# A change to a kernel

A Trainium2 kernel in raw Bass. Each change is traced through the code before it is run; then its result is given, and at the end why.

## The inputs

From the reference program:

~~~python
kernel_name = 'mk_adj_resnorm_d4_adj_r2_2de0ff'
~~~

The reference program's inputs, by name, type and shape:

~~~text
x: float32 [8, 1024, 128]
adj: float32 [1024, 1024]
L0_gnn_W: float32 [128, 128]
L0_gnn_b_lin: float32 [128]
L0_gnn_b: float32 [128]
L1_gnn_W1: float32 [128, 256]
L1_gnn_W2: float32 [256, 512]
L1_gnn_W3: float32 [512, 128]
L2_gnn_W1: float32 [256, 128]
L2_gnn_b1: float32 [256]
L2_gnn_g1: float32 [256]
L2_gnn_be1: float32 [256]
L2_gnn_W2: float32 [128, 256]
L2_gnn_b2: float32 [128]
L2_gnn_g2: float32 [128]
L2_gnn_be2: float32 [128]
L3_gnn_W: float32 [128, 384]
~~~

## The kernel

This version passes the check below. Parts that the changes do not touch are left out, as marked.

~~~python
from contextlib import ExitStack
import concourse.bass as bass
import concourse.mybir as mybir
F32 = mybir.dt.float32
F32R = mybir.dt.float32r
BF16 = mybir.dt.bfloat16
ALU = mybir.AluOpType
ACT = mybir.ActivationFunctionType
AX = mybir.AxisListType
P = 128
NB = 8
N = 1024
NT = N // P
C = 128
BANK = 512
HALVES = N // BANK
BC = NT * C
# ... lines 18 to 20 left out
def as_f32(ap):
    return ap.bitcast(F32)
class Mem:
# ... lines 24 to 27 left out
    def ps(self, name, shape, dt=F32):
        return self.ctx.enter_context(self.nc.psum_tensor(f"{self.tag}_{name}", shape, dt))
# ... lines 30 to 33 left out
def setup(nc, x, adj, keep):
    with ExitStack() as ctx:
# ... lines 36 to 46 left out
        def _(sp):
            for t in range(NT):
                sp.dma_start(a_f[:, t, :], adj[t * P:(t + 1) * P, :]).then_inc(adj_in[t], 16)
# ... lines 50 to 52 left out
            sp.wait_ge(x_in, 16 * NB)
        @block.gpsimd
        def _(pool):
            nc.gpsimd.memset(keep.ident[:], 0.0).then_inc(zeroed, 1)
# ... lines 57 to 60 left out
        def _(dve):
            dve.wait_ge(ident_done, 1)
            nc.vector.tensor_copy(keep.ident_b[:], keep.ident[:]).then_inc(ident_cast, 1)
            for t in range(NT):
                dve.wait_ge(adj_in[t], 16)
                nc.vector.tensor_tensor(a2[:, t, :], a_f[:, t, :], a_f[:, t, :], ALU.mult).then_inc(a2_done, 1)
                nc.vector.tensor_scalar(keep.neg_a[:, t, :], a_f[:, t, :], -1.0, None, ALU.mult).then_inc(a_done, 1)
# ... lines 68 to 79 left out
        def _(act):
            for mt in range(NT):
                act.wait_ge(tr_done, mt + 1)
                nc.scalar.copy(keep.a2t[:, mt, :], pt[:, mt % 4, :]).then_inc(ev_done, 1)
class RowNorm:
# ... lines 85 to 93 left out
    def wait_slot(self, eng, n):
        eng.wait_ge(self.normed, n + 1)
    def wait_done(self, eng, n):
        eng.wait_ge(self.normed, n + 3)
    def vector(self, nc, dve, y, n, slot):
        for t in range(self.width):
            nc.vector.bn_stats(self.stats[:, slot, t, :], y[:, t, :]).then_inc(self.own, 1)
        for t in range(self.width):
            dve.wait_ge(self.own, n * self.width + t + 1)
            dve.sem_inc(self.passed, 1)
            nc.vector.bn_aggr(self.mv[:, slot, t, :], self.stats[:, slot, t, :]).then_inc(self.mv_ready, 1)
# ... lines 105 to 110 left out
    def pool(self, nc, pool, y, out, n, slot):
# ... lines 112 to 114 left out
        nc.gpsimd.tensor_tensor(self.ve[:, slot, :], var, self.consts[:, 0, :], ALU.add).then_inc(self.pool_own, 1)
        nc.gpsimd.tensor_tensor(y, y, mean[:, :, None].broadcast_to(shape), ALU.subtract).then_inc(self.pool_own, 1)
        pool.wait_ge(self.pool_own, 2 + 3 * n + 2)
        nc.gpsimd.tensor_tensor(self.rstd[:, slot, :], self.ve[:, slot, :], self.consts[:, 1, :], ALU.pow).then_inc(self.pool_own, 1)
        pool.wait_ge(self.pool_own, 2 + 3 * n + 3)
        pool.sem_inc(self.pool_passed, 1)
        nc.gpsimd.tensor_tensor(out, y, self.rstd[:, slot, :, None].broadcast_to(shape), ALU.mult).then_inc(self.normed, 1)
def over_graphs(eng, ahead, behind, step):
    def where(b, par):
        def at(d):
            return (b + d, (par + d) % 2) if not isinstance(b, int) or 0 <= b + d < NB else None
# ... lines 126 to 135 left out
def walk(eng, steps, lead, tail, step):
    def where(b, par, first, last):
        def at(k):
            if k < 0:
                return None if first else (b - 1, 1 - par, k + steps)
            if k >= steps:
                return None if last else (b + 1, 1 - par, k - steps)
            return b, par, k
        return at
    def graph(b, par, first=False, last=False):
        for st in range(steps):
            step(where(b, par, first, last), st)
    for st in range(-lead, 0):
        step(where(0, 0, True, False), st)
    graph(0, 0, first=True)
    with eng.Fori(0, NB // 2 - 1) as r:
        graph(2 * r + 1, 1)
        graph(2 * r + 2, 0)
    graph(NB - 1, 1, last=True)
    for st in range(steps, steps + tail):
        step(where(NB - 1, 1, False, True), st)
# ... lines 157 to 165 stand in the diff
        bl = m.sb("bl", [P, 1])
        bo = m.sb("bo", [P, C])
        xc = m.sb("xc", [P, BC])
        xb = m.sb("xb", [P, 2, NT, C])
        xT = m.sb("xT", [P, N])
        hT = m.sb("hT", [P, N])
        hT_hi = [m.sb(f"hT_hi{k}", [P, N], F32R) for k in range(2)]
        hT_lo = [m.sb(f"hT_lo{k}", [P, N], F32R) for k in range(2)]
        h_n = [m.sb(f"h_n{k}", [P, NT, C]) for k in range(2)]
        t_s = m.sb("t_s", [P, 4, N])
        e_s = m.sb("e_s", [P, 4, N])
        rmin = m.sb("rmin", [P, STEPS])
        rsum, rinv = m.sb("rsum", [P, NT]), m.sb("rinv", [P, NT])
        et = [m.sb(f"et{k}", [P, NT, PW]) for k in range(2)]
        oT = m.sb("oT", [P, 2, PW])
        y = m.sb("y", [P, 2, 2, C])
# ... lines 182 to 193 stand in the diff
            eng.wait_ge(s[name], count + CREDIT.get(name, 0))
        def free(eng, name, use):
            eng.wait_ge(s[name], use + 1)
        @block.sync
        def _(sp):
            sp.dma_start(w_f[:], W).then_inc(w_in, 16)
            sp.dma_start(bl[:], b_lin.rearrange("(p o) -> p o", o=1)).then_inc(w_in, 16)
            sp.dma_start(bo[:], b_out.rearrange("(o c) -> o c", o=1).broadcast_to([P, C])).then_inc(w_in, 16)
        @block.tensor
        def _(pe):
            def prepare(b, par, j):
                kind, n = divmod(j, 2)
                if j == 0:
# ... lines 207 to 216 stand in the diff
                        last = nc.tensor.transpose(pX[:, cols], xc[:, (4 * n + t) * P:(4 * n + t + 1) * P], keep.ident[:])
                    elif kind == 2:
                        last = nc.tensor.transpose(pX[:, cols], hT[:, (4 * n + t) * P:(4 * n + t + 1) * P], keep.ident[:])
                if kind == 1:
                    last = nc.tensor.matmul(pX[:], w_f[:], xT[:, n * BANK:(n + 1) * BANK], start=True, stop=True)
                last.then_inc(s["x_ps"], 1)
            def turn(b, par, st):
                pe.wait_ge(s["e_done"], b * STEPS + st + 1)
                for k in range(2):
                    free(pe, f"et_done{k}", b * STEPS + st)
                    for j in range(4):
                        last = nc.tensor.transpose(pE[k][:, j * P:(j + 1) * P], e_s[:, st % 4, (4 * k + j) * P:(4 * k + j + 1) * P],
                                                   keep.ident[:])
# ... lines 230 to 236 stand in the diff
                    for n, (l, r) in enumerate(((hi, hi), (hi, lo), (lo, hi))):
                        last = nc.tensor.matmul(pS[st % 2][:, k, :], l[:, st * P:(st + 1) * P], r[:, k * BANK:(k + 1) * BANK],
                                                start=n == 0, stop=n == 2)
                last.then_inc(s["s_ps"], 1)
            def attend(b, par, ib, tiles):
                if 0 in tiles:
# ... lines 243 to 277 stand in the diff
        def _(act):
# ... lines 279 to 285 stand in the diff
                    nc.scalar.activation(hT[:, part], pX[:], ACT.Identity, bias=bl[:]).then_inc(s["hT_done"], 1)
                    act.wait_ge(s["hT_done"], b * HALVES + n + 1)
                    nc.scalar.copy(hT_hi[par][:, part], hT[:, part]).then_inc(s["hi_done"], 1)
                else:
                    nc.scalar.copy(h_n[par][:, 4 * n:4 * n + 4, :].rearrange("p t c -> p (t c)"), pX[:]).then_inc(s["x_left"], 1)
            def exponential(b, par, st):
                act.wait_ge(s["l_done"], b * STEPS + st + 1)
                nc.scalar.activation(e_s[:, st % 4, :], e_s[:, st % 4, :], ACT.Exp, bias=rmin[:, st:st + 1], scale=-1.0,
                                     accum_out=rsum[:, st:st + 1]).then_inc(s["e_done"], 1)
            def evacuate(b, par, st):
                if st % 2 == 0:
                    free(act, "v_ps", b * PAIRS + st // 2)
                for k in range(2):
                    done(act, f"et_ps{k}", b * STEPS + st + 1)
                    nc.scalar.copy(et[st // 2 % 2][:, 4 * k:4 * k + 4, (st % 2) * P:(st % 2 + 1) * P],
                                   pE[k][:].rearrange("p (j i) -> p j i", i=P)).then_inc(s[f"et_done{k}"], 1)
# ... lines 302 to 319 stand in the diff
        def _(pool):
            for name, n in CREDIT.items():
                for _ in range(n):
                    pool.sem_inc(s[name], 1)
            norm.pool_init(nc, pool)
# ... lines 325 to 331 stand in the diff
                pool.wait_ge(s["x_cur"], b + 1)
                if not first:
                    free(pool, "y_done", (b - 1) * PAIRS)
                nc.gpsimd.tensor_tensor(xb[:, par], xc[:].rearrange("p (t c) -> p t c", c=C),
                                        bo[:, None, :].broadcast_to([P, NT, C]), ALU.add).then_inc(s["xb_done"], 1)
            def step(at, st):
# ... lines 338 to 349 left out
        def _(dve):
            def prepare(b, par, j):
                kind, n = divmod(j, 2)
                if kind == 1:
                    part = slice(n * BANK, (n + 1) * BANK)
                    dve.wait_ge(s["hi_done"], b * HALVES + n + 1)
                    nc.vector.tensor_tensor(hT_lo[par][:, part], hT[:, part], as_f32(hT_hi[par][:, part]), ALU.subtract)\
                        .then_inc(s["x_left"], 1)
            def masked(b, par, st):
                done(dve, "s_ps", b * STEPS + st + 1)
                nc.vector.tensor_tensor(t_s[:, st % 4, :], pS[st % 2][:].rearrange("p a b -> p (a b)"), keep.neg_a[:, st, :],
                                        ALU.mult).then_inc(s["t_done"], 1)
            def no_edge(b, par, st):
                done(dve, "t_done", b * STEPS + st + 1)
                free(dve, "et_ps1", b * STEPS + st)
                nc.vector.tensor_scalar(e_s[:, st % 4, :], t_s[:, st % 4, :], 0.0, -NEG, ALU.is_equal, ALU.mult).then_inc(s["u_done"], 1)
            def row_min(b, par, st):
                dve.wait_ge(s["u_done"], b * STEPS + st + 1)
                dve.sem_inc(s["passed"], 1)
                nc.vector.tensor_tensor_reduce(out=e_s[:, st % 4, :], in0=e_s[:, st % 4, :], in1=t_s[:, st % 4, :],
                                               scale=1.0, scalar=3e38, op0=ALU.add, op1=ALU.min,
                                               accum_out=rmin[:, st:st + 1]).then_inc(s["l_done"], 1)
            def finish(b, par, ib):
                two = slice(2 * ib, 2 * ib + 2)
                nc.vector.reciprocal(rinv[:, two], rsum[:, two]).then_inc(s["rinv_done"], 1)
                dve.wait_ge(s["rinv_done"], b * PAIRS + ib + 1)
                done(dve, "o_ps", b * PAIRS + ib + 1)
                if ib == 0:
                    dve.wait_ge(s["xb_done"], b + 1)
# ... lines 379 to 401 stand in the diff
    def __init__(self, jobs):
        self.jobs = jobs
        self.index = {j: n for n, (j, _) in enumerate(jobs)}
        self.trip = {"p": len(jobs), "a": sum("a" in e for _, e in jobs), "d": sum("d" in e for _, e in jobs)}
    def bank(self, job):
        return self.index[job] % 8
# ... lines 408 to 410 left out
    def before(self, job, back=8):
        n = self.index[job] - back
        return self.jobs[n] if n >= 0 else None
def split_weights(nc, dve, pairs, sem):
    for n, (w, hi, lo) in enumerate(pairs):
        nc.vector.tensor_copy(hi, w).then_inc(sem, 1)
        dve.wait_ge(sem, 2 * n + 1)
        nc.vector.tensor_tensor(lo, w, as_f32(hi), ALU.subtract).then_inc(sem, 1)
def layer1(nc, W1, W2, W3, keep):
# ... lines 420 to 441 left out
    with ExitStack() as ctx:
# ... lines 443 to 447 left out
        n_hi, n_lo = ([m.sb(f"n_{k}{g}", [P, NT * H1], F32R) for g in range(G)] for k in ("hi", "lo"))
        f_hi, f_lo = ([m.sb(f"f_{k}{g}", [P, B1 * N], F32R) for g in range(G)] for k in ("hi", "lo"))
# ... lines 450 to 453 left out
        ps = [m.ps(f"ps{k}", [P, BANK]) for k in range(8)]
# ... lines 455 to 460 left out
        def _(sp):
            sp.dma_start(w1_f[:], W1).then_inc(s["w_in"], 16)
            sp.dma_start(w2_f[:].rearrange("p (k h) -> p k h", h=H2), W2.rearrange("(k p) h -> p k h", p=P)).then_inc(s["w_in"], 16)
            sp.dma_start(w3[:], W3.rearrange("(k p) h -> p k h", p=P)).then_inc(s["w_in"], 16)
        @block.tensor
        def _(pe):
# ... lines 467 to 469 left out
            with pe.Fori(0, NB // G) as r:
# ... lines 471 to 475 left out
                def free(job):
                    before = order.before(job)
                    if before:
                        emptied(before[0])
                    else:
                        emptied(jobs[order.index[job] - 8][0], trips=0)
# ... lines 482 to 552 left out
        def _(act):
            for t in range(NT):
                if t >= 4:
                    act.wait_ge(s["rows"], t - 3)
                nc.scalar.activation(h2t[t % 4 // 2][:, t % 2 * 2:t % 2 * 2 + 2, :].rearrange("p q n -> p (q n)"), keep.neg_a[:, t, :],
                                     ACT.Copy, accum_out=keep.rows[:, t:t + 1]).then_inc(s["rows"], 1)
# ... lines 559 to 592 left out
        def _(dve):
            dve.wait_ge(s["w_in"], 48)
            split_weights(nc, dve, ((w1_f[:], w1_hi[:], w1_lo[:]), (w2_f[:], w2_hi[:], w2_lo[:])), s["w_split"])
            def split_x(b, g):
                x_g, part = keep.x_all[:, bass.ds(b * BC, BC)], slice(BC, 2 * BC)
# ... lines 598 to 600 left out
            def trip(r, last):
# ... lines 602 to 608 left out
                for job, by in order.jobs:
# ... lines 610 to 615 left out
                    part = slice(n * BANK, (n + 1) * BANK)
# ... lines 617 to 641 left out
def layer2_graph(nc, W1, b1, g1, be1, W2, b2, g2, be2, keep, l2):
    with ExitStack() as ctx:
# ... lines 644 to 707 left out
        def _(dve):
# ... lines 709 to 713 left out
            for mt in range(NT):
# ... lines 715 to 720 left out
                nc.vector.tensor_tensor_reduce(out=scratch[:, mt % 2, :], in0=as_f32(keep.a2t[:, mt, mt * P:(mt + 1) * P]), in1=keep.ident[:],
                                               scale=1.0, scalar=0.0, op0=ALU.mult, op1=ALU.add,
# ... lines 723 to 732 left out
def layer2_hidden(nc, keep, l2):
    KH = 2
    with ExitStack() as ctx:
# ... lines 736 to 746 left out
        def half(n):
# ... lines 748 to 756 left out
        def _(pe):
# ... lines 758 to 773 left out
            def step(at):
# ... lines 775 to 781 left out
        def _(act):
# ... lines 783 to 792 left out
            def step(at):
# ... lines 794 to 799 left out
        def _(dve):
            def split_x(b, par):
# ... lines 802 to 807 left out
                nc.vector.tensor_tensor(x_lo[par][:], xs_g, as_f32(x_hi[par][:]), ALU.subtract).then_inc(s["x_lo"], 1)
            def low(b, par):
                for n in range(HALVES):
                    dve.wait_ge(s["agg_ps"], b * HALVES + n + 1)
                    nc.vector.tensor_tensor(agg[par][:, half(n)], pA[par][n][:], l2.dinv_all[:, half(n)], ALU.mult).then_inc(s["agg_done"], 1)
# ... lines 813 to 815 left out
            def statistics(b, par):
                for j, (n, k) in enumerate(JOBS):
                    dve.wait_ge(s["hid_out"], (b + 1) * HJ + j + 1)
                    nc.vector.bn_stats(l2.stats[:, k, bass.ds((b * HALVES + n) * 6, 6)],
                                       l2.hT[:, k, bass.ds(b * N + n * BANK, BANK)]).then_inc(s["stats"], 1)
            def step(at):
# ... lines 822 to 828 left out
def batch_norm_terms(nc, dve, stats, g, be, t, sems, k, done):
# ... lines 830 to 834 left out
    nc.vector.tensor_tensor(t["scale"][:, k:k + 1], t["rstd"][:, k:k + 1], g, ALU.mult).then_inc(own, 1)
    dve.wait_ge(own, 3 * k + 2)
    nc.vector.tensor_tensor(t["mean_s"][:, k:k + 1], t["mv"][:, k, 0:1], t["scale"][:, k:k + 1], ALU.mult).then_inc(own, 1)
    dve.wait_ge(own, 3 * k + 3)
    nc.vector.tensor_tensor(t["shift"][:, k:k + 1], be, t["mean_s"][:, k:k + 1], ALU.subtract).then_inc(done, 1)
# ... lines 840 to 843 left out
def layer2_output(nc, keep, l2):
    KH, H = 2, 2 * P
    with ExitStack() as ctx:
# ... lines 847 to 855 left out
        ps = [m.ps(f"ps{k}", [P, HALVES, BANK]) for k in range(2)]
# ... lines 857 to 859 left out
        oT = l2.hT[:, 0, :]
# ... lines 861 to 879 left out
        def _(pe):
            def product(at):
# ... lines 882 to 888 left out
                last.then_inc(s["o_ps"], 1)
# ... lines 890 to 898 left out
        def _(act):
            def rectify(b, par):
                if not isinstance(b, int) or b >= 2:
                    act.wait_ge(s["o_ps"], b - 1)
                for k in range(KH):
                    nc.scalar.activation(r_f[:, par, k, :], l2.hT[:, k, bass.ds(b * N, N)], ACT.Relu,
                                         bias=t1["shift"][:, k:k + 1], scale=t1["scale"][:, k:k + 1]).then_inc(s["r_done"], 1)
            def first(at):
                if ahead := at(1):
                    rectify(*ahead)
                if now := at(0):
                    b, par = now
                    act.wait_ge(s["o_ps"], b + 1)
# ... lines 912 to 914 left out
            def second(at):
                b, par = at(0)
                if not isinstance(b, int) or b >= 2:
                    act.wait_ge(s["y_done"], b - 1)
                nc.scalar.activation(z[:, par, :], oT[:, bass.ds(b * N, N)], ACT.Identity, bias=t2["shift"][:],
                                     scale=t2["scale"][:]).then_inc(s["z_done"], 1)
# ... lines 921 to 925 left out
        def _(dve):
# ... lines 927 to 929 left out
            def split(b, par):
                for k in range(KH):
# ... lines 932 to 934 left out
                    nc.vector.tensor_tensor(r_lo[:, par, k], r_f[:, par, k], as_f32(r_hi[:, par, k]), ALU.subtract).then_inc(s["r_lo"], 1)
            def first(at):
                if ahead := at(1):
                    split(*ahead)
                if now := at(0):
                    b, par = now
                    dve.wait_ge(s["o_done"], b + 1)
                    for n in range(HALVES):
                        nc.vector.bn_stats(stats2[:, bass.ds((b * HALVES + n) * 6, 6)],
                                           oT[:, bass.ds(b * N + n * BANK, BANK)]).then_inc(s["stats"], 1)
            def second(at):
# ... lines 946 to 948 left out
                nc.vector.tensor_tensor(y[:, par].rearrange("p t c -> p (t c)"), flat(pz[par]), keep.x_all[:, bass.ds(b * BC, BC)], ALU.add)\
                    .then_inc(s["y_done"], 1)
                dve.wait_ge(s["y_done"], b + 1)
                norm.vector(nc, dve, y[:, par], b, par)
            over_graphs(dve, 1, 0, first)
            dve.wait_ge(s["stats"], NB * HALVES)
# ... lines 955 to 969 left out
        layer2_hidden(nc, keep, l2)
        layer2_output(nc, keep, l2)
def layer3(nc, W, keep, out):
    NH, HD = 4, 32
    PAIRS = NT // 2
    STEPS = NT * NH
# ... lines 976 to 982 stand in the diff
    ATTEND = {0: [0], 1: [1], 2: [2], 3: [3], 4: [4], 5: [5], 6: [6, 7]}
    LOADS = 16 * 4 * NH
    with ExitStack() as ctx:
        m = Mem(nc, ctx, "l3")
        w = m.sb("w", [P, 3 * C])
        xT = m.sb("xT", [P, N])
        hi_s, lo_s = m.sb("hi_s", [P, N], F32R), m.sb("lo_s", [P, N], F32R)
        k4 = [m.sb(f"k4_{k}", [P, NH, N], F32R) for k in range(2)]
        q4 = m.sb("q4", [P, NH, N], F32R)
        v_n = [m.sb(f"v_n{k}", [P, NT, C]) for k in range(2)]
        e_s = m.sb("e_s", [P, 4, N])
        rmin = m.sb("rmin", [P, STEPS])
        rsum, rinv = m.sb("rsum", [P, PAIRS, 2, NH]), m.sb("rinv", [P, 2, 2, NH])
        et = [m.sb(f"et{k}", [P, NH, NT, PW]) for k in range(2)]
        oT = m.sb("oT", [P, 2, PW])
        y = m.sb("y", [P, 2, 2, C])
        norm = RowNorm(m, 2)
# ... lines 1000 to 1016 stand in the diff
            sp.dma_start(w[:, 2 * C:3 * C], W[:, 2 * C:3 * C]).then_inc(s["out_done1"], 16)
# ... lines 1018 to 1055 stand in the diff
        def _(pool):
            for name, n in CREDIT.items():
# ... lines 1058 to 1088 stand in the diff
                        last = nc.tensor.matmul(pX[:, t * P:(t + 1) * P], xT[:, at:at + P], w[:, 2 * C:3 * C], start=True, stop=True)
                else:
                    at = C if kind == K else 0
                    last = nc.tensor.matmul(pX[:], w[:, at:at + C], xT[:, n * BANK:(n + 1) * BANK], start=True, stop=True)
                last.then_inc(s["x_ps"], 1)
            def turn(b, par, st):
                pe.wait_ge(s["e_done"], b * STEPS + st + 1)
# ... lines 1096 to 1101 left out
            def scores(b, par, st):
                ib, h, i2 = st // 8, st % 8 // 2, st % 2
                at = (2 * ib + i2) * P
                free(pe, "l_done", b * STEPS + st)
                if st == 0:
                    pe.wait_ge(s["k_in"], LOADS * (b + 1))
                if st in (0, STEPS // 2):
                    pe.wait_ge(s[f"q_in{2 * st // STEPS}"], LOADS * (b + 1))
# ... lines 1110 to 1113 left out
            def attend(b, par, ib, tiles):
# ... lines 1115 to 1123 left out
                                                et[ib % 2][:, h, j, :], start=j == 0, stop=j == NT - 1)
                if NT - 1 in tiles:
                    last.then_inc(s["v_ps"], 1)
            def turn_out(b, par, ib):
                done(pe, "oT_done", b * PAIRS + ib + 1)
                if not (isinstance(b, int) and b == 0 and ib == 0):
                    pe.wait_ge(s["turned_left"], b * PAIRS + ib)
# ... lines 1131 to 1151 stand in the diff
        @block.scalar
# ... lines 1153 to 1170 stand in the diff
                                     accum_out=rsum[:, st // 8, st % 2, st % 8 // 2:st % 8 // 2 + 1]).then_inc(s["e_done"], 1)
            def evacuate(b, par, st):
                ib, h, i2 = st // 8, st % 8 // 2, st % 2
                if st % 8 == 0:
                    free(act, "v_ps", b * PAIRS + ib)
                done(act, "et_ps0", b * STEPS + st + 1)
                nc.scalar.copy(et[ib % 2][:, h, 0:4, i2 * P:(i2 + 1) * P], pE[0][:].rearrange("p (j i) -> p j i", i=P))\
                    .then_inc(s["et_done0"], 1)
                if st in BOTH:
                    done(act, "et_ps1", b * STEPS + st + 1)
                    nc.scalar.copy(et[ib % 2][:, h, 4:8, i2 * P:(i2 + 1) * P], pE[1][:].rearrange("p (j i) -> p j i", i=P))\
                        .then_inc(s["et_done1"], 1)
            def copy_sum(b, par, ib):
                done(act, "v_ps", b * PAIRS + ib + 1)
                free(act, "o_ps", b * PAIRS + ib)
                nc.scalar.copy(oT[:, ib % 2, :], pV[:]).then_inc(s["oT_done"], 1)
            def step(at, st):
                if ahead := at(st + 1):
                    exponential(*ahead)
                if now := at(st):
                    evacuate(*now)
                if (behind := at(st - 8)) and behind[2] % 8 == 7:
                    copy_sum(behind[0], behind[1], behind[2] // 8)
# ... lines 1194 to 1209 stand in the diff
                free(dve, "et_ps1", b * STEPS + st)
                dve.sem_inc(s["passed"], 1)
                nc.vector.tensor_tensor_reduce(out=e_s[:, st % 4, :], in0=pS[st % 2][:].rearrange("p a b -> p (a b)"),
                                               in1=keep.neg_a[:, 2 * ib + i2, :], scale=1.0, scalar=3e38, op0=ALU.add, op1=ALU.min,
                                               accum_out=rmin[:, st:st + 1]).then_inc(s["l_done"], 1)
            def evacuate(b, par, st):
                ib, h, i2 = st // 8, st % 8 // 2, st % 2
# ... lines 1217 to 1219 left out
                nc.vector.tensor_copy(et[ib % 2][:, h, 4:8, i2 * P:(i2 + 1) * P], pE[1][:].rearrange("p (j i) -> p j i", i=P))\
                    .then_inc(s["et_done1"], 1)
            def finish(b, par, v):
                n, slot = b * PAIRS + v, v % 2
                two = slice(2 * v, 2 * v + 2)
                nc.vector.reciprocal(rinv[:, slot], rsum[:, v]).then_inc(s["rinv0"], 1)
                dve.wait_ge(s["rinv0"], n + 1)
                nc.vector.tensor_tensor(rinv[:, slot], rinv[:, slot], keep.has_edge[:, two, None].broadcast_to([P, 2, NH]), ALU.mult)\
                    .then_inc(s["rinv1"], 1)
                dve.wait_ge(s["rinv1"], n + 1)
                done(dve, "o_ps", n + 1)
                norm.wait_slot(dve, n)
# ... lines 1232 to 1243 stand in the diff
                if ahead := at(st + 2):
                    row_min(*ahead)
                if st not in BOTH and (now := at(st)):
# ... lines 1247 to 1257 stand in the diff
        m = Mem(nc, ctx, "keep")
        keep = Keep()
        keep.x_all = m.sb("x_all", [P, NB * BC])
        keep.neg_a = m.sb("neg_a", [P, NT, N], BF16)
        keep.ident = m.sb("ident", [P, P])
        keep.ident_b = m.sb("ident_b", [P, P], BF16)
        keep.rows = m.sb("rows", [P, NT])
        keep.has_edge = m.sb("has_edge", [P, NT])
# ... lines 1266 to 1287 left out
~~~

## The check

Each version is built for the chip and then run in the instruction-level simulator with its race detector on. The run must end, and the outputs must be finite and agree with the reference within bounds. A version can fail by a data race, a semaphore race, a deadlock, NaN or inf, wrong values, a read of memory that it has not written, or a refusal by the build. The simulator fills memory that was never written with NaN and refuses most reads of bytes that still belong to an earlier tile.

## Change 1, to the kernel above

~~~diff
--- before.py
+++ after.py
@@ -157,9 +157,9 @@
 def layer0(nc, W, b_lin, b_out, keep):
     PAIRS = NT // 2
     PW = 2 * P
-    PREP = 6
     STEPS = NT
-    FIRST = 1
+    PREP = range(1, 7)
+    NP = len(PREP)
     with ExitStack() as ctx:
         m = Mem(nc, ctx, "l0")
         w_f = m.sb("w_f", [P, C])
@@ -182,12 +182,12 @@
         norm = RowNorm(m, 2)
         pS = [m.ps(f"pS{k}", [P, HALVES, BANK]) for k in range(2)]
         pE = [m.ps(f"pE{k}", [P, BANK]) for k in range(2)]
-        pV = m.ps("pV", [P, PW])
+        pV = m.ps("pV", [P, 2, PW])
         pX = m.ps("pX", [P, BANK])
         s = {n: m.sem(n) for n in (
             "w_in", "passed", "x_cur", "xb_done", "x_ps", "x_left", "hT_done", "hi_done", "s_ps", "t_done", "u_done", "l_done",
             "e_done", "et_ps0", "et_ps1", "et_done0", "et_done1", "v_ps", "oT_done", "o_ps", "rinv_done", "y_done")}
-        CREDIT = {"t_done": 2, "et_ps1": 4, "et_done0": 1, "et_done1": 1, "v_ps": 2, "oT_done": 1, "o_ps": 2, "y_done": 1, "x_left": 1}
+        CREDIT = {"t_done": 2, "et_ps1": 4, "et_done0": 1, "et_done1": 1, "v_ps": 2, "o_ps": 2, "y_done": 1, "x_left": 1}
         w_in = s["w_in"]
         block = ctx.enter_context(nc.Block())
         def done(eng, name, count):
@@ -207,10 +207,7 @@
                     pe.wait_ge(s["x_cur"], b + 1)
                 if kind == 2:
                     pe.wait_ge(s["hT_done"], b * HALVES + n + 1)
-                free(pe, "x_left", b * PREP + j)
-                turned = (b - 1) * PAIRS + (j + FIRST) // 2 - 1
-                if not isinstance(turned, int) or turned > 0:
-                    done(pe, "y_done", turned)
+                free(pe, "x_left", b * NP + j)
                 for t in range(4):
                     cols = slice(t * P, (t + 1) * P)
                     if kind == 0:
@@ -230,7 +227,7 @@
                     last.then_inc(s[f"et_ps{k}"], 1)
             def scores(b, par, st):
                 if st == 0:
-                    done(pe, "x_left", b * PREP + 4)
+                    done(pe, "x_left", b * NP + 4)
                 free(pe, "t_done", b * STEPS + st)
                 hi, lo = hT_hi[par], hT_lo[par]
                 for k in range(HALVES):
@@ -243,35 +240,30 @@
                     done(pe, "et_done0", b * STEPS + 2 * ib + 2)
                     done(pe, "et_done1", b * STEPS + 2 * ib + 2)
                     if ib == 0:
-                        done(pe, "x_left", b * PREP + PREP)
-                    free(pe, "oT_done", b * PAIRS + ib)
+                        done(pe, "x_left", b * NP + NP)
+                    free(pe, "y_done", b * PAIRS + ib)
                 for j in tiles:
-                    last = nc.tensor.matmul(pV[:], h_n[par][:, j, :], et[ib % 2][:, j, :], start=j == 0, stop=j == NT - 1)
+                    last = nc.tensor.matmul(pV[:, 0, :], h_n[par][:, j, :], et[ib % 2][:, j, :], start=j == 0, stop=j == NT - 1)
                 if NT - 1 in tiles:
                     last.then_inc(s["v_ps"], 1)
             def turn_out(b, par, ib):
-                done(pe, "oT_done", b * PAIRS + ib + 1)
-                free(pe, "y_done", b * PAIRS + ib)
-                ahead = max(2 * ib + 4 - FIRST, 0) if 2 * ib + 4 < STEPS else PREP + max(2 * ib + 4 - STEPS - FIRST, 0)
-                if isinstance(b, int):
-                    ahead = min(ahead, (NB - 1 - b) * PREP)
-                done(pe, "x_left", (b + 1) * PREP + ahead)
+                pe.wait_ge(s["oT_done"], b * PAIRS + ib + 1)
                 for i2 in range(2):
-                    last = nc.tensor.transpose(pX[:, i2 * P:(i2 + 1) * P], oT[:, ib % 2, i2 * P:(i2 + 1) * P], keep.ident[:])
+                    last = nc.tensor.transpose(pV[:, 1, i2 * P:(i2 + 1) * P], oT[:, ib % 2, i2 * P:(i2 + 1) * P], keep.ident[:])
                 last.then_inc(s["o_ps"], 1)
             def step(at, st):
                 if now := at(st):
                     turn(*now)
                 if (behind := at(st - 3)) and behind[2] % 2 == 1:
                     turn_out(behind[0], behind[1], behind[2] // 2)
+                if st in PREP and (later := at(st + STEPS)):
+                    prepare(later[0], later[1], PREP.index(st))
                 if ahead := at(st + 3):
                     scores(*ahead)
                 if behind := at(st - 2):
                     attend(behind[0], behind[1], behind[2] // 2, (range(0, 4), range(4, 8))[behind[2] % 2])
-                if FIRST <= st < FIRST + PREP and (later := at(st + STEPS)):
-                    prepare(later[0], later[1], st - FIRST)
             pe.wait_ge(w_in, 48)
-            for j in range(PREP):
+            for j in range(NP):
                 prepare(0, 0, j)
             walk(pe, STEPS, 3, 3, step)
         @block.scalar
@@ -279,7 +271,7 @@
             def prepare(b, par, j):
                 kind, n = divmod(j, 2)
                 part = slice(n * BANK, (n + 1) * BANK)
-                act.wait_ge(s["x_ps"], b * PREP + j + 1)
+                act.wait_ge(s["x_ps"], b * NP + j + 1)
                 if kind == 0:
                     nc.scalar.copy(xT[:, part], pX[:]).then_inc(s["x_left"], 1)
                 elif kind == 1:
@@ -302,18 +294,18 @@
             def copy_sum(b, par, ib):
                 done(act, "v_ps", b * PAIRS + ib + 1)
                 free(act, "o_ps", b * PAIRS + ib)
-                nc.scalar.copy(oT[:, ib % 2, :], pV[:]).then_inc(s["oT_done"], 1)
+                nc.scalar.copy(oT[:, ib % 2, :], pV[:, 0, :]).then_inc(s["oT_done"], 1)
             def step(at, st):
                 if ahead := at(st + 1):
                     exponential(*ahead)
                 if now := at(st):
                     evacuate(*now)
+                if st in PREP and (later := at(st + STEPS)):
+                    prepare(later[0], later[1], PREP.index(st))
                 if (behind := at(st - 2)) and behind[2] % 2 == 1:
                     copy_sum(behind[0], behind[1], behind[2] // 2)
-                if FIRST <= st < FIRST + PREP and (later := at(st + STEPS)):
-                    prepare(later[0], later[1], st - FIRST)
             act.wait_ge(w_in, 48)
-            for j in range(PREP):
+            for j in range(NP):
                 prepare(0, 0, j)
             walk(act, STEPS, 1, 2, step)
         @block.gpsimd
@@ -325,7 +317,7 @@
             pool.wait_ge(w_in, 48)
             def take_x(b, par, first):
                 if not first:
-                    pool.wait_ge(s["x_ps"], (b - 1) * PREP + 2)
+                    pool.wait_ge(s["x_ps"], (b - 1) * NP + 2)
                     pool.wait_ge(s["xb_done"], b)
                 nc.gpsimd.tensor_copy(xc[:], keep.x_all[:, bass.ds(b * BC, BC)]).then_inc(s["x_cur"], 1)
             def add_bias(b, par, first):
@@ -379,23 +371,23 @@
                 norm.wait_slot(dve, b * PAIRS + ib)
                 for i2 in range(2):
                     t = 2 * ib + i2
-                    last = nc.vector.scalar_tensor_tensor(out=y[:, ib % 2, i2, :], in0=pX[:, i2 * P:(i2 + 1) * P],
+                    last = nc.vector.scalar_tensor_tensor(out=y[:, ib % 2, i2, :], in0=pV[:, 1, i2 * P:(i2 + 1) * P],
                                                           scalar=rinv[:, t:t + 1], in1=xb[:, par, t, :], op0=ALU.mult, op1=ALU.add)
                 last.then_inc(s["y_done"], 1)
                 done(dve, "y_done", b * PAIRS + ib + 1)
                 norm.vector(nc, dve, y[:, ib % 2], b * PAIRS + ib, ib % 2)
             def step(at, st):
+                if (behind := at(st - 3)) and behind[2] % 2 == 1:
+                    finish(behind[0], behind[1], behind[2] // 2)
                 if ahead := at(st + 3):
                     masked(*ahead)
-                if (behind := at(st - 3)) and behind[2] % 2 == 1:
-                    finish(behind[0], behind[1], behind[2] // 2)
+                if st in PREP and (later := at(st + STEPS)):
+                    prepare(later[0], later[1], PREP.index(st))
                 if ahead := at(st + 2):
                     row_min(*ahead)
                 if ahead := at(st + 3):
                     no_edge(*ahead)
-                if FIRST <= st < FIRST + PREP and (later := at(st + STEPS)):
-                    prepare(later[0], later[1], st - FIRST)
-            for j in range(PREP):
+            for j in range(NP):
                 prepare(0, 0, j)
             walk(dve, STEPS, 3, 3, step)
 class Order:
@@ -976,7 +968,7 @@
     PW = 2 * P
     SCALE = float(HD) ** -0.5
     X, K, V, Q = range(4)
-    PREP = {9: (X, 0), 10: (X, 1), 11: (K, 0), 12: (K, 1), 17: (V, 0), 18: (V, 1), 19: (Q, 0), 20: (Q, 1)}
+    PREP = {9: (X, 0), 10: (X, 1), 11: (K, 0), 12: (K, 1), 18: (Q, 0), 19: (Q, 1), 21: (V, 0), 22: (V, 1)}
     ORDER = list(PREP.values())
     NP = len(ORDER)
     BOTH = range(1, STEPS, 4)
@@ -1000,17 +992,34 @@
         pS = [m.ps(f"pS{k}", [P, HALVES, BANK]) for k in range(2)]
         pE = [m.ps(f"pE{k}", [P, BANK]) for k in range(2)]
         pV = m.ps("pV", [P, PW])
-        pX = m.ps("pX", [P, BANK])
+        p_prep = m.ps("p_prep", [P, BANK])
+        START = [p_prep[:], pS[0][:, 0, :], pS[0][:, 1, :], pS[1][:, 0, :], pS[1][:, 1, :], pE[0][:], pE[1][:], p_prep[:]]
         s = {n: m.sem(n) for n in (
             "passed", "sp_passed", "x_cur", "x_ps", "x_left", "hi_done", "k_in", "q_in0", "q_in1",
             "s_ps", "l_done", "e_done", "et_ps0", "et_ps1", "et_done0", "et_done1", "v_ps", "oT_done", "o_ps",
             "rinv0", "rinv1", "scaled", "turned_left", "y_done", "out_done0", "out_done1")}
-        CREDIT = {"l_done": 2, "et_ps1": 4, "et_done0": 1, "et_done1": 1, "v_ps": 2, "oT_done": 1, "o_ps": 2, "x_left": 1}
+        CREDIT = {"l_done": 2, "et_ps1": 4, "et_done0": 1, "et_done1": 1, "v_ps": 2, "x_cur": 1, "oT_done": 1, "o_ps": 2, "x_left": 1}
         block = ctx.enter_context(nc.Block())
         def done(eng, name, count):
             eng.wait_ge(s[name], count + CREDIT.get(name, 0))
         def free(eng, name, use):
             eng.wait_ge(s[name], use + 1)
+        def load_k(eng, par, g, src):
+            for h in range(NH):
+                eng.dma_start(as_f32(k4[par][g * HD:(g + 1) * HD, h, :]), as_f32(src[h * HD:(h + 1) * HD, :])).then_inc(s["k_in"], 16)
+        def load_q(eng, g, half):
+            part = slice(half * BANK, (half + 1) * BANK)
+            for h in range(NH):
+                eng.dma_start(as_f32(q4[g * HD:(g + 1) * HD, h, part]), as_f32((hi_s, lo_s)[g // 2][h * HD:(h + 1) * HD, part]))\
+                    .then_inc(s[f"q_in{half}"], 16)
+        first_k = k4[1][:, 0, :], k4[1][:, 1, :]
+        def load_first(eng, kind, groups):
+            done(eng, "x_left", ORDER.index((kind, 1)) + 1)
+            for g in groups:
+                if kind == K:
+                    load_k(eng, 0, g, first_k[g % 2])
+                else:
+                    load_q(eng, g, 0)
         @block.sync
         def _(sp):
             sp.dma_start(w[:, 0:2 * C], W[:, 0:2 * C]).then_inc(s["out_done0"], 16)
@@ -1018,38 +1027,32 @@
             def stack_k(b, par):
                 done(sp, "x_left", b * NP + ORDER.index((K, 1)) + 1)
                 for g in range(4):
-                    for h in range(NH):
-                        sp.dma_start(as_f32(k4[par][g * HD:(g + 1) * HD, h, :]),
-                                     as_f32((hi_s, lo_s)[g % 2][h * HD:(h + 1) * HD, :])).then_inc(s["k_in"], 16)
-            def stack_q(b, half):
-                part = slice(half * BANK, (half + 1) * BANK)
-                for g in range(4):
-                    for h in range(NH):
-                        sp.dma_start(as_f32(q4[g * HD:(g + 1) * HD, h, part]),
-                                     as_f32((hi_s, lo_s)[g // 2][h * HD:(h + 1) * HD, part])).then_inc(s[f"q_in{half}"], 16)
+                    load_k(sp, par, g, (hi_s, lo_s)[g % 2])
             def store(b, v):
                 norm.wait_done(sp, b * PAIRS + v)
                 sp.sem_inc(s["sp_passed"], 1)
                 sp.dma_start(out[bass.ds(b, 1), v * PW:(v + 1) * PW, :].rearrange("o (t p) c -> p (o t) c", p=P), y[:, v % 2])\
                     .then_inc(s[f"out_done{v % 2}"], 16)
             def step(at, st):
-                if (behind := at(st - 12)) and behind[2] % 8 == 7:
+                if (behind := at(st - 15)) and behind[2] % 8 == 7:
                     store(behind[0], behind[2] // 8)
                 if st == 13 and (later := at(st + STEPS)):
                     stack_k(later[0], later[1])
-                if st == 21 and (later := at(st + STEPS)):
-                    done(sp, "x_left", later[0] * NP + NP)
+                if st == 20 and (later := at(st + STEPS)):
+                    done(sp, "x_left", later[0] * NP + ORDER.index((Q, 1)) + 1)
                     sp.sem_inc(s["sp_passed"], 1)
                     done(sp, "s_ps", (later[0] - 1) * STEPS + STEPS // 2)
-                    stack_q(later[0], 0)
+                    for g in range(4):
+                        load_q(sp, g, 0)
                 if st == STEPS - 1 and (later := at(st + STEPS)):
                     done(sp, "s_ps", later[0] * STEPS)
-                    stack_q(later[0], 1)
-            stack_k(0, 0)
-            done(sp, "x_left", NP)
-            stack_q(0, 0)
-            stack_q(0, 1)
-            walk(sp, STEPS, 0, 12, step)
+                    for g in range(4):
+                        load_q(sp, g, 1)
+            load_first(sp, K, (0, 1))
+            load_first(sp, Q, (0, 1))
+            for g in range(4):
+                load_q(sp, g, 1)
+            walk(sp, STEPS, 0, 15, step)
             for k in range(2):
                 sp.wait_ge(s[f"out_done{k}"], 16 * (NB * PAIRS // 2 + 1))
         @block.gpsimd
@@ -1058,31 +1061,35 @@
                 for _ in range(n):
                     pool.sem_inc(s[name], 1)
             norm.pool_init(nc, pool)
-            def take_x(b, par, first):
-                if not first:
+            def take_x(b, par):
+                if not isinstance(b, int) or b > 1:
                     pool.wait_ge(s["v_ps"], (b - 1) * PAIRS + CREDIT["v_ps"])
                 nc.gpsimd.tensor_copy(v_n[par][:].rearrange("p t c -> p (t c)"), keep.x_all[:, bass.ds(b * BC, BC)]).then_inc(s["x_cur"], 1)
             def step(at, st):
                 if st == 8 and (later := at(STEPS)):
-                    take_x(later[0], later[1], False)
-                if (behind := at(st - 11)) and behind[2] % 8 == 7:
+                    take_x(later[0], later[1])
+                if (behind := at(st - 14)) and behind[2] % 8 == 7:
                     n, v = behind[0] * PAIRS + behind[2] // 8, behind[2] // 8
                     norm.pool(nc, pool, y[:, v % 2], y[:, v % 2], n, v % 2)
-            take_x(0, 0, True)
-            walk(pool, STEPS, 0, 11, step)
+            walk(pool, STEPS, 0, 14, step)
         @block.tensor
         def _(pe):
             def prepare(b, par, kind, n):
                 j = ORDER.index((kind, n))
-                if j == 0:
-                    pe.wait_ge(s["x_cur"], b + 1)
-                free(pe, "x_left", b * NP + j)
+                start = isinstance(b, int) and b == 0
+                pX, x_t = (START[j], keep.x_all[:, 0:BC].rearrange("p (t c) -> p t c", c=C)) if start else (p_prep, v_n[par])
+                if start and kind != X:
+                    done(pe, "x_left", n + 1)
+                elif not start:
+                    if j == 0:
+                        pe.wait_ge(s["x_cur"], b + 1)
+                    free(pe, "x_left", b * NP + j)
                 turned = (b - 1) * PAIRS + list(PREP)[j] // 8 - 1
                 if not isinstance(turned, int) or turned > 0:
                     pe.wait_ge(s["turned_left"], turned)
                 if kind == X:
                     for t in range(4):
-                        last = nc.tensor.transpose(pX[:, t * P:(t + 1) * P], v_n[par][:, 4 * n + t, :], keep.ident[:])
+                        last = nc.tensor.transpose(pX[:, t * P:(t + 1) * P], x_t[:, 4 * n + t, :], keep.ident[:])
                 elif kind == V:
                     for t in range(4):
                         at = (4 * n + t) * P
@@ -1131,21 +1138,22 @@
                 last_graph = isinstance(b, int) and b == NB - 1
                 done(pe, "x_left", (b + 1) * NP + (0 if last_graph else sum(st < 8 * ib + 16 for st in PREP)))
                 for i2 in range(2):
-                    last = nc.tensor.transpose(pX[:, i2 * P:(i2 + 1) * P], oT[:, ib % 2, i2 * P:(i2 + 1) * P], keep.ident[:])
+                    last = nc.tensor.transpose(p_prep[:, i2 * P:(i2 + 1) * P], oT[:, ib % 2, i2 * P:(i2 + 1) * P], keep.ident[:])
                 last.then_inc(s["o_ps"], 1)
             def step(at, st):
                 if now := at(st):
                     turn(*now)
+                if st in PREP and (later := at(st + STEPS)):
+                    prepare(later[0], later[1], *PREP[st])
                 if ahead := at(st + 3):
                     scores(*ahead)
                 if (behind := at(st - 9)) and behind[2] % 8 == 7:
                     turn_out(behind[0], behind[1], behind[2] // 8)
                 if (behind := at(st - 8)) and behind[2] % 8 in ATTEND:
                     attend(behind[0], behind[1], behind[2] // 8, ATTEND[behind[2] % 8])
-                if st in PREP and (later := at(st + STEPS)):
-                    prepare(later[0], later[1], *PREP[st])
             pe.wait_ge(s["out_done0"], 16)
             pe.wait_ge(s["out_done1"], 16)
+            done(pe, "x_left", 0)
             for kind, n in ORDER:
                 prepare(0, 0, kind, n)
             walk(pe, STEPS, 3, 9, step)
@@ -1153,18 +1161,22 @@
         def _(act):
             def prepare(b, par, kind, n):
                 part = slice(n * BANK, (n + 1) * BANK)
-                if (kind, n) == (K, 0):
-                    if not (isinstance(b, int) and b == 0):
-                        act.wait_ge(s["q_in1"], LOADS * b)
-                if (kind, n) == (Q, 0):
+                start = isinstance(b, int) and b == 0
+                pX = START[ORDER.index((kind, n))] if start else p_prep
+                if (kind, n) == (K, 0) and not start:
+                    act.wait_ge(s["q_in1"], LOADS * b)
+                if (kind, n) == (Q, 0) and not start:
                     act.wait_ge(s["k_in"], LOADS * (b + 1))
+                if (kind, n) == (V, 0) and start:
+                    done(act, "x_left", ORDER.index((V, 0)))
                 act.wait_ge(s["x_ps"], b * NP + ORDER.index((kind, n)) + 1)
+                hi = first_k[0] if start and kind == K else hi_s
                 if kind == X:
                     nc.scalar.copy(xT[:, part], pX[:]).then_inc(s["x_left"], 1)
                 elif kind == V:
                     nc.scalar.copy(v_n[par][:, 4 * n:4 * n + 4, :].rearrange("p t c -> p (t c)"), pX[:]).then_inc(s["x_left"], 1)
                 else:
-                    nc.scalar.activation(hi_s[:, part], pX[:], ACT.Copy, scale=-SCALE if kind == Q else 1.0).then_inc(s["hi_done"], 1)
+                    nc.scalar.activation(hi[:, part], pX[:], ACT.Copy, scale=-SCALE if kind == Q else 1.0).then_inc(s["hi_done"], 1)
             def exponential(b, par, st):
                 act.wait_ge(s["l_done"], b * STEPS + st + 1 + CREDIT["l_done"])
                 nc.scalar.activation(e_s[:, st % 4, :], e_s[:, st % 4, :], ACT.Exp, bias=rmin[:, st:st + 1], scale=-1.0,
@@ -1194,16 +1206,22 @@
                 if st in PREP and (later := at(st + STEPS)):
                     prepare(later[0], later[1], *PREP[st])
             for kind, n in ORDER:
+                if (kind, n) == (V, 0):
+                    load_first(act, K, (2, 3))
                 prepare(0, 0, kind, n)
+            load_first(act, Q, (2, 3))
             walk(act, STEPS, 1, 8, step)
         @block.vector
         def _(dve):
             def prepare(b, par, kind, n):
                 if kind in (K, Q):
                     part = slice(n * BANK, (n + 1) * BANK)
+                    start = isinstance(b, int) and b == 0
+                    pX = START[ORDER.index((kind, n))] if start else p_prep
+                    hi, lo = first_k if start and kind == K else (hi_s, lo_s)
                     dve.wait_ge(s["hi_done"], b * 4 + 2 * (kind == Q) + n + 1)
-                    nc.vector.scalar_tensor_tensor(out=lo_s[:, part], in0=pX[:], scalar=-SCALE if kind == Q else 1.0,
-                                                   in1=as_f32(hi_s[:, part]), op0=ALU.mult, op1=ALU.subtract).then_inc(s["x_left"], 1)
+                    nc.vector.scalar_tensor_tensor(out=lo[:, part], in0=pX[:], scalar=-SCALE if kind == Q else 1.0,
+                                                   in1=as_f32(hi[:, part]), op0=ALU.mult, op1=ALU.subtract).then_inc(s["x_left"], 1)
             def row_min(b, par, st):
                 ib, i2 = st // 8, st % 2
                 done(dve, "s_ps", b * STEPS + st + 1)
@@ -1232,12 +1250,14 @@
                 dve.wait_ge(s[f"out_done{slot}"], 16 * (b * (PAIRS // 2) + v // 2 + 1))
                 for i2 in range(2):
                     nc.vector.tensor_tensor(y[:, slot, i2, :].rearrange("p (h d) -> p h d", d=HD),
-                                            pX[:, i2 * P:(i2 + 1) * P].rearrange("p (h d) -> p h d", d=HD),
+                                            p_prep[:, i2 * P:(i2 + 1) * P].rearrange("p (h d) -> p h d", d=HD),
                                             rinv[:, slot, i2, :, None].broadcast_to([P, NH, HD]), ALU.mult)\
                         .then_inc(s["turned_left" if i2 else "scaled"], 1)
                 dve.wait_ge(s["turned_left"], n + 1)
                 y_two = y[:, slot].rearrange("p t c -> p (t c)")
                 nc.vector.tensor_tensor(y_two, y_two, keep.x_all[:, bass.ds(b * BC + v * PW, PW)], ALU.add).then_inc(s["y_done"], 1)
+            def statistics(b, par, v):
+                n, slot = b * PAIRS + v, v % 2
                 dve.wait_ge(s["y_done"], n + 1)
                 norm.vector(nc, dve, y[:, slot], n, slot)
             def step(at, st):
@@ -1247,11 +1267,13 @@
                     evacuate(*now)
                 if (behind := at(st - 10)) and behind[2] % 8 == 7:
                     finish(behind[0], behind[1], behind[2] // 8)
+                if (behind := at(st - 14)) and behind[2] % 8 == 7:
+                    statistics(behind[0], behind[1], behind[2] // 8)
                 if st in PREP and (later := at(st + STEPS)):
                     prepare(later[0], later[1], *PREP[st])
             for kind, n in ORDER:
                 prepare(0, 0, kind, n)
-            walk(dve, STEPS, 2, 10, step)
+            walk(dve, STEPS, 2, 14, step)
 def graph_layers(nc, x, adj, L0_W, L0_b_lin, L0_b, L1_W1, L1_W2, L1_W3, L2_W1, L2_b1, L2_g1, L2_be1, L2_W2, L2_b2, L2_g2, L2_be2,
                  L3_W, out):
     with ExitStack() as ctx:
~~~

### Trace

1. The diff in order.
- L0 constants: `PREP = range(1, 7)`, `NP = 6`.
- L0 PSUM: `pV` becomes [P, 2, PW]. `oT_done` loses its credit.
- L0 PE: `prepare` drops its `y_done` wait. `attend` frees on `y_done`. `turn_out` writes `pV[:, 1]` and loses two waits. The step order changes.
- L0 ACT and DVE: new step orders. `finish` reads `pV[:, 1]`.
- L3: Q is prepared at 18, 19 and V at 21, 22. `START` spreads graph 0 over banks. `x_cur` gains a credit.
- L3: `first_k` in `k4[1]` is scratch. ACT also issues loads. `take_x(0)` goes.
- L3: statistics, pool norm and store move to lags 14, 14 and 15.

2. L0 banks. `pV` is 2*256*4 = 2048 B, one bank. `pS` takes 4, `pE` 2, `pX` 1: 8 in all. L3 also totals 8.

3. Can a transpose into `pV[:, 1]` clear bits of an open group in `pV[:, 0]`? The Trainium skill's PSUM page says a first matmul clears the whole bank's bits. Group ib runs at PE steps 2ib+2 (tiles 0-3) and 2ib+3 (tiles 4-7). `turn_out(ib)` runs at 2ib+4, ahead of `attend(ib+1)` in the same step. No group is open then.

4. Do two engines meet in that bank? ACT reads half 0 after `v_ps`. PE transposes only after `oT_done` >= n+1, real since the credit is gone. DVE reads half 1 after `o_ps`. `attend(n)` waits `y_done` >= n+1, credit 1, so n real: `finish(n-1)` has read. This also covers the wait removed from `turn_out`. ACT's next read follows attend n+1. The three are serial.

5. Does that chain deadlock? `attend` at PE step 2ib+2 needs `finish(ib-1)`, first in DVE step 2ib+2. It needs `turn_out(ib-1)`, earlier in the same PE step, which needs `copy_sum` at ACT step 2ib+1. ACT there needs PE's prepare and attend of step 2ib+1 and row_min(2ib+2) from DVE step 2ib. All point backwards. At st 5, `scores` of the next graph needs four real `x_left`, from steps 1-4. The last graph makes no later prepare.

6. `finish` now precedes `masked`: is `rsum` ordered before `reciprocal`? In a middle trip, `masked(2ib+6)` at the previous step saw PE step 2ib+3, whose turn waited for exponential 2ib+3; columns 2ib and 2ib+1 are covered. In the tail, finish(2) follows finish(1)'s `o_ps`, after turn(6), covering 4 and 5; finish(3) follows finish(2)'s, after turn(7), covering 6 and 7. Closed.

7. The `y_done` wait dropped from L0 `prepare` protected `pX` from DVE's read of the turned sum, which now lives in `pV`. Remaining `pX` readers release it by `x_left`. `h_n` for b+1 is written at steps 5 and 6, after attend of b-1 ended at step 1.

8. L3 graph 0, sources. X transposes read `keep.x_all`, the resident activations, instead of `v_n[0]`. V then writes both halves of `v_n[0]` before attention. `take_x` of graph 1 makes `x_cur` 2, matching b+1 = 2. It skips `v_ps`, but `v_n[1]` has no earlier reader. From b = 2 it waits (b-1)*4+2, four real at b = 2.

9. L3 start, `x_left`. PE first waits 1, the last pool credit, so all credits precede its work. ACT adds X0 and X1 (2, 3). K0's DVE increment needs `hi_done`, raised by a later ACT instruction; the PSUM page makes ACT's queue strict FIFO. K0, K1, Q0, Q1 give 4, 5, 6, 7. ACT waits 7 before V0 (6 + credit), then V0, V1 give 8, 9. PE's K0 wait of 2 and K1 wait of 3 name X0 and X1. Each threshold has one meaning.

10. Banks at start: j0 `p_prep`, j1 `pS[0]` half 0, j2 half 1, j3 and j4 `pS[1]`, j5 `pE[0]`, j6 `pE[1]`, j7 `p_prep`. j7 follows PE's wait for X1, so X0's read is over. DVE reads each K/Q bank after ACT's `hi_done`. scores(0) waits `k_in` and `q_in0`, whose loads need x_left 5 and 7, so j1-j5 are read. turn(0) rewrites `pE[1]` after `e_done`, queued behind V0's copy. Graph 1's X0 waits x_left 9, covering j7.

11. Is `first_k` overwritten early? SP and ACT each issue two groups of four: 16 loads, 16*16 = 256 = LOADS on `k_in`. PE waits 256 before scores(0). `stack_k(1)` waits x_left 13, after graph 1's K1, which PE issues later. So both reads of `k4[1]` and writes of `k4[0]` landed. F32R outputs and `as_f32` reads match the use of `hi_s`.

12. Q at start: `q_in0` gets 8 loads from SP and 8 from ACT, 256; `q_in1` gets 16 from SP. `hi_s` is rewritten by graph 1's K0 after ACT waits q_in1 256, and PE had waited q_in0. Later Q0 waits `k_in` 256(b+1). SP step 20 waits Q1 (index 5, so 6 real) and 16 real `s_ps` before replacing half 0.

13. New PREP against `turn_out`. At st 16 the sum below 16 is 4; at 24 it is 8; the carried ones at 0 and 8 count 8 and nothing new starts before 9. Prepare's `turned` gives 0 for 9-12 and 1 for 18-22, with finish(0) at 17. The attend wait lines are left out, but step 24's wait already covers V for later graphs, and ACT's `et_done` follows V in graph 0.

14. Lags. Finish v is at 8v+17, statistics and pool norm at 8v+21, store at 8v+22. The next use of the slot is at 8v+33. Tails 14, 14 and 15 reach steps 45, 45 and 46, exactly v = 3. Store v = 3 falls at SP step 14 of the next graph, ahead of finish(1) at 25 that needs it. `wait_slot` in finish precedes `bn_stats`, so statistics slots are free. `pool_init` is left out; its increments seem to touch pool-owned semaphores.

15. Forecast: no fault is found. The riskiest new access is the shared `pV` bank in L0, closed by `free(pe, "y_done", b * PAIRS + ib)` with `turn_out` placed before `attend`. The next is `first_k`, closed by PE's `k_in` wait. The version should pass.

Verdict before the run: it passes the check (chance of passing: 85 in 100).

### Result

The version passed the check.

## Why change 1 passed

A near version failed with a semaphore race:

~~~text
SemaphoreRace: Activation (I-9435) increments semaphore 223:l3_x_left from 2 to 3 and is not ordered after PE (I-6616)'s wait for it >= 2, which can be met by Pool (I-6331) (incremented it to 1) and also by this update: on hardware the wait may pass after either.
~~~

From that version to this one:

~~~diff
--- before.py
+++ after.py
@@ -1014,11 +1014,11 @@
                     .then_inc(s[f"q_in{half}"], 16)
         first_k = k4[1][:, 0, :], k4[1][:, 1, :]
-        def load_first(eng, groups):
-            done(eng, "x_left", ORDER.index((K, 1)) + 1)
+        def load_first(eng, kind, groups):
+            done(eng, "x_left", ORDER.index((kind, 1)) + 1)
             for g in groups:
-                load_k(eng, 0, g, first_k[g % 2])
-            done(eng, "x_left", ORDER.index((Q, 1)) + 1)
-            for g in groups:
-                load_q(eng, g, 0)
+                if kind == K:
+                    load_k(eng, 0, g, first_k[g % 2])
+                else:
+                    load_q(eng, g, 0)
         @block.sync
         def _(sp):
@@ -1049,5 +1049,6 @@
                     for g in range(4):
                         load_q(sp, g, 1)
-            load_first(sp, (0, 1))
+            load_first(sp, K, (0, 1))
+            load_first(sp, Q, (0, 1))
             for g in range(4):
                 load_q(sp, g, 1)
@@ -1071,5 +1072,4 @@
                     n, v = behind[0] * PAIRS + behind[2] // 8, behind[2] // 8
                     norm.pool(nc, pool, y[:, v % 2], y[:, v % 2], n, v % 2)
-            load_first(pool, (2, 3))
             walk(pool, STEPS, 0, 14, step)
         @block.tensor
@@ -1154,4 +1154,5 @@
             pe.wait_ge(s["out_done0"], 16)
             pe.wait_ge(s["out_done1"], 16)
+            done(pe, "x_left", 0)
             for kind, n in ORDER:
                 prepare(0, 0, kind, n)
@@ -1206,5 +1207,8 @@
                     prepare(later[0], later[1], *PREP[st])
             for kind, n in ORDER:
+                if (kind, n) == (V, 0):
+                    load_first(act, K, (2, 3))
                 prepare(0, 0, kind, n)
+            load_first(act, Q, (2, 3))
             walk(act, STEPS, 1, 8, step)
         @block.vector
~~~

The place most exposed is graph 0's start in layer 3. There `prepare` takes the `start` branch and skips `free(pe, "x_left", b * NP + j)`, which for j = 0 was a wait for 1 and so put Pool's single `x_left` credit ahead of all preparation.

What keeps it right is `done(pe, "x_left", 0)`. With the credit of 1 it waits for 1, and PE issues X0's transposes after it. ACT's X0 and X1 copies wait on `x_ps`, so the credit is always the first increment. PE's wait for 2 before K0 then means the credit plus X0, and the wait for 3 before K1 means X1 as well.

The near version lacked that line. Its message says PE's wait for `l3_x_left` >= 2 can be met by Pool's increment and also by ACT's update from 2 to 3. The wait is likely K0's and the ACT update X1's copy. If Pool's credit is late, X0 and X1 alone reach 2; if it is early, the credit and X0 do.

The deciding rule comes from the message: an increment that could also meet a wait must be ordered after that wait or after the increments that the wait counted. What the near version would do on a chip was not run.

The trace in hindsight. The forecast was right. Step 9 decided it: "PE first waits 1, the last pool credit, so all credits precede its work", followed by the count 2, 3 for X0 and X1, 4 to 7 for K and Q, and 8, 9 for V. The near message confirms that this ordering carries weight, although step 15 ranked the shared `pV` bank and `first_k` above it. Step 13 leans on attend lines left out, and step 14 guesses about `pool_init` with "seem to touch pool-owned semaphores". The pass settles both doubts for the simulator only.

To carry over. When a first trip gets its own branch that skips a wait on a semaphore with pre-added credits, check that something else still orders those credits before the first real increment, so that each later threshold is met by one set of increments.
